# Reworking the on-chip lookup of the four picked tables: operand passes in the one-hot matmuls

A Trainium2 kernel in raw Bass, reviewed for correctness before it was run.

## The reference

~~~python
import numpy as np
import jax
import jax.numpy as jnp
def _softmax(x, axis=-1):
    return jax.nn.softmax(x, axis=axis)
def _gelu(x):
    return jax.nn.gelu(x, approximate=True)
def _silu(x):
    return jax.nn.silu(x)
def _sigmoid(x):
    return jax.nn.sigmoid(x)
def _layernorm(x, axis=-1, eps=1e-05):
    m = jnp.mean(x, axis=axis, keepdims=True)
    v = jnp.var(x, axis=axis, keepdims=True)
    return (x - m) / jnp.sqrt(v + eps)
def _scatter_add(tgt, idx, src, axis=0):
    return tgt.at[idx].add(src)
def _segment_sum(src, seg, n):
    return jax.ops.segment_sum(src, seg, n)
kernel_name = 'mk_dlrm_tower_d1_rec_r8_7775a5'
def setup_inputs(seed: int=0):
    np.random.seed(seed)
    _w = jnp.asarray
    def _rec_inputs():
        import jax
        import jax.numpy as jnp
        _tk = jax.random.key(seed)
        ids = jnp.stack([jax.random.randint(jax.random.fold_in(_tk, 200 + f), (512,), 0, v, jnp.int32) for f, v in enumerate([125000, 12500, 12500, 12500, 1250, 1250, 1250, 1250, 1000, 12500, 1000, 1000, 1000, 1250, 12500, 1250, 1000, 1250, 1250, 12500, 12500, 12500, 1000, 1000, 1000, 1000])], axis=1)
        tbl_0 = 0.05 * jax.random.normal(jax.random.fold_in(_tk, 500 + 0), (125000, 128), jnp.float32)
        tbl_1 = 0.05 * jax.random.normal(jax.random.fold_in(_tk, 500 + 1), (12500, 128), jnp.float32)
        tbl_2 = 0.05 * jax.random.normal(jax.random.fold_in(_tk, 500 + 2), (12500, 128), jnp.float32)
        tbl_3 = 0.05 * jax.random.normal(jax.random.fold_in(_tk, 500 + 3), (12500, 128), jnp.float32)
        tbl_4 = 0.05 * jax.random.normal(jax.random.fold_in(_tk, 500 + 4), (1250, 128), jnp.float32)
        tbl_5 = 0.05 * jax.random.normal(jax.random.fold_in(_tk, 500 + 5), (1250, 128), jnp.float32)
        tbl_6 = 0.05 * jax.random.normal(jax.random.fold_in(_tk, 500 + 6), (1250, 128), jnp.float32)
        tbl_7 = 0.05 * jax.random.normal(jax.random.fold_in(_tk, 500 + 7), (1250, 128), jnp.float32)
        tbl_8 = 0.05 * jax.random.normal(jax.random.fold_in(_tk, 500 + 8), (1000, 128), jnp.float32)
        tbl_9 = 0.05 * jax.random.normal(jax.random.fold_in(_tk, 500 + 9), (12500, 128), jnp.float32)
        tbl_10 = 0.05 * jax.random.normal(jax.random.fold_in(_tk, 500 + 10), (1000, 128), jnp.float32)
        tbl_11 = 0.05 * jax.random.normal(jax.random.fold_in(_tk, 500 + 11), (1000, 128), jnp.float32)
        tbl_12 = 0.05 * jax.random.normal(jax.random.fold_in(_tk, 500 + 12), (1000, 128), jnp.float32)
        tbl_13 = 0.05 * jax.random.normal(jax.random.fold_in(_tk, 500 + 13), (1250, 128), jnp.float32)
        tbl_14 = 0.05 * jax.random.normal(jax.random.fold_in(_tk, 500 + 14), (12500, 128), jnp.float32)
        tbl_15 = 0.05 * jax.random.normal(jax.random.fold_in(_tk, 500 + 15), (1250, 128), jnp.float32)
        tbl_16 = 0.05 * jax.random.normal(jax.random.fold_in(_tk, 500 + 16), (1000, 128), jnp.float32)
        tbl_17 = 0.05 * jax.random.normal(jax.random.fold_in(_tk, 500 + 17), (1250, 128), jnp.float32)
        tbl_18 = 0.05 * jax.random.normal(jax.random.fold_in(_tk, 500 + 18), (1250, 128), jnp.float32)
        tbl_19 = 0.05 * jax.random.normal(jax.random.fold_in(_tk, 500 + 19), (12500, 128), jnp.float32)
        tbl_20 = 0.05 * jax.random.normal(jax.random.fold_in(_tk, 500 + 20), (12500, 128), jnp.float32)
        tbl_21 = 0.05 * jax.random.normal(jax.random.fold_in(_tk, 500 + 21), (12500, 128), jnp.float32)
        tbl_22 = 0.05 * jax.random.normal(jax.random.fold_in(_tk, 500 + 22), (1000, 128), jnp.float32)
        tbl_23 = 0.05 * jax.random.normal(jax.random.fold_in(_tk, 500 + 23), (1000, 128), jnp.float32)
        tbl_24 = 0.05 * jax.random.normal(jax.random.fold_in(_tk, 500 + 24), (1000, 128), jnp.float32)
        tbl_25 = 0.05 * jax.random.normal(jax.random.fold_in(_tk, 500 + 25), (1000, 128), jnp.float32)
        _rk = jax.random.fold_in(_tk, 7)
        r_dense_features = -0.000520686 + 1.00062 * jax.random.normal(jax.random.fold_in(_rk, 101), (512, 128), jnp.float32)
        W_top1 = 0.0405887 * jax.random.normal(jax.random.fold_in(_tk, 801), (607, 512), jnp.float32)
        W_top2 = 0.0441942 * jax.random.normal(jax.random.fold_in(_tk, 802), (512, 256), jnp.float32)
        W_top3 = 0.0625 * jax.random.normal(jax.random.fold_in(_tk, 803), (256, 1), jnp.float32)
        b_top1 = jnp.zeros((512,), jnp.float32)
        b_top2 = jnp.zeros((256,), jnp.float32)
        return (r_dense_features, ids, tbl_0, tbl_1, tbl_2, tbl_3, tbl_4, tbl_5, tbl_6, tbl_7, tbl_8, tbl_9, tbl_10, tbl_11, tbl_12, tbl_13, tbl_14, tbl_15, tbl_16, tbl_17, tbl_18, tbl_19, tbl_20, tbl_21, tbl_22, tbl_23, tbl_24, tbl_25, W_top1, b_top1, W_top2, b_top2, W_top3)
    r_dense_features, ids, tbl_0, tbl_1, tbl_2, tbl_3, tbl_4, tbl_5, tbl_6, tbl_7, tbl_8, tbl_9, tbl_10, tbl_11, tbl_12, tbl_13, tbl_14, tbl_15, tbl_16, tbl_17, tbl_18, tbl_19, tbl_20, tbl_21, tbl_22, tbl_23, tbl_24, tbl_25, W_top1, b_top1, W_top2, b_top2, W_top3 = _rec_inputs()
    def _L0_rec_setup():
        import jax, jax.numpy as jnp
        import numpy as np
        F = 26
        key = jax.random.key(seed)
        k1, k2 = jax.random.split(key)
        B, D = (2048, 128)
        dense_features = jax.random.normal(k1, (B, D), dtype=jnp.float32)
        sparse_features = jax.random.normal(k2, (B, F, D), dtype=jnp.float32)
        return {'dense_features': dense_features, 'sparse_features': sparse_features}
    _L0_rec_all = _L0_rec_setup()
    _L0_rec_in = {k: v for k, v in _L0_rec_all.items() if k in ()}
    del _L0_rec_all
    return {'r_dense_features': r_dense_features, 'ids': ids, 'tbl_0': tbl_0, 'tbl_1': tbl_1, 'tbl_2': tbl_2, 'tbl_3': tbl_3, 'tbl_4': tbl_4, 'tbl_5': tbl_5, 'tbl_6': tbl_6, 'tbl_7': tbl_7, 'tbl_8': tbl_8, 'tbl_9': tbl_9, 'tbl_10': tbl_10, 'tbl_11': tbl_11, 'tbl_12': tbl_12, 'tbl_13': tbl_13, 'tbl_14': tbl_14, 'tbl_15': tbl_15, 'tbl_16': tbl_16, 'tbl_17': tbl_17, 'tbl_18': tbl_18, 'tbl_19': tbl_19, 'tbl_20': tbl_20, 'tbl_21': tbl_21, 'tbl_22': tbl_22, 'tbl_23': tbl_23, 'tbl_24': tbl_24, 'tbl_25': tbl_25, 'W_top1': W_top1, 'b_top1': b_top1, 'W_top2': W_top2, 'b_top2': b_top2, 'W_top3': W_top3}
def reference(r_dense_features, ids, tbl_0, tbl_1, tbl_2, tbl_3, tbl_4, tbl_5, tbl_6, tbl_7, tbl_8, tbl_9, tbl_10, tbl_11, tbl_12, tbl_13, tbl_14, tbl_15, tbl_16, tbl_17, tbl_18, tbl_19, tbl_20, tbl_21, tbl_22, tbl_23, tbl_24, tbl_25, W_top1, b_top1, W_top2, b_top2, W_top3):
    import jax
    import jax.numpy as jnp
    def _L0_rec_ref(dense_features, sparse_features):
        import jax, jax.numpy as jnp
        import numpy as np
        F = 26
        B, D = dense_features.shape
        combined = jnp.concatenate((dense_features[:, None, :], sparse_features), axis=1)
        interactions = jnp.einsum('bfd,bgd->bfg', combined, combined)
        iu, ju = jnp.triu_indices(F + 1, k=1)
        interactions_flat = interactions[:, iu, ju]
        return jnp.concatenate((dense_features, interactions_flat), axis=1)
    e = jnp.stack([tbl_0[ids[:, 0]], tbl_1[ids[:, 1]], tbl_2[ids[:, 2]], tbl_3[ids[:, 3]], tbl_4[ids[:, 4]], tbl_5[ids[:, 5]], tbl_6[ids[:, 6]], tbl_7[ids[:, 7]], tbl_8[ids[:, 8]], tbl_9[ids[:, 9]], tbl_10[ids[:, 10]], tbl_11[ids[:, 11]], tbl_12[ids[:, 12]], tbl_13[ids[:, 13]], tbl_14[ids[:, 14]], tbl_15[ids[:, 15]], tbl_16[ids[:, 16]], tbl_17[ids[:, 17]], tbl_18[ids[:, 18]], tbl_19[ids[:, 19]], tbl_20[ids[:, 20]], tbl_21[ids[:, 21]], tbl_22[ids[:, 22]], tbl_23[ids[:, 23]], tbl_24[ids[:, 24]], tbl_25[ids[:, 25]]], axis=1)
    z = _L0_rec_ref(r_dense_features, e)
    z = z.reshape(z.shape[0], -1)
    h = jnp.concatenate([z, r_dense_features], axis=1)
    h = jnp.maximum(h @ W_top1 + b_top1, 0.0)
    h = jnp.maximum(h @ W_top2 + b_top2, 0.0)
    y = h @ W_top3
    return y
_drawn_inputs = setup_inputs
def setup_inputs(seed=0):
    import zlib
    import numpy as np
    out = dict(_drawn_inputs(seed))
    spreads = {'b_top1': (0.0, 0.1), 'b_top2': (0.0, 0.1)}
    factors = {}
    for name, (base, spread) in spreads.items():
        noise = np.random.default_rng([zlib.crc32(name.encode()), seed]).standard_normal(out[name].shape)
        drawn = base * np.exp(spread * noise) if base else spread * noise
        out[name] = jnp.asarray(drawn.astype(out[name].dtype))
    for name, factor in factors.items():
        out[name] = (out[name] * factor).astype(out[name].dtype)
    return out
~~~

## The kernel before

This version passed the check below.

~~~python
import concourse.bass as bass
from concourse import mybir
from contextlib import ExitStack
BATCH = 512
DIM = 128
TABLES = 26
FEATS = TABLES + 1
ROWS = 128
TILES = BATCH // ROWS
HID1, HID2 = 512, 256
PAIRS = FEATS * (FEATS - 1) // 2
PICKED = [8, 10, 11, 12]
PICKS = len(PICKED)
PICK_VOCAB = 1000
PICK_CHUNKS = 8
PICK_PARTS = PICK_VOCAB // PICK_CHUNKS
PIECES = 2
GATHERED = [i for i in range(TABLES) if i not in PICKED]
FIXED = 1 + PICKS
SLOTS = [0] + [i + 1 for i in PICKED] + [i + 1 for i in GATHERED]
RING = 4
GROUP_SIZES = [4, 4, 4, 4, 2, 2, 1, 1]
GROUPS = [range(sum(GROUP_SIZES[:g]), sum(GROUP_SIZES[:g + 1])) for g in range(len(GROUP_SIZES))]
PAIR_ROWS = FEATS - 1
BUNCH = 16
BUNCHES = ROWS // BUNCH
USES = len(GROUPS) + BUNCHES
assert sum(GROUP_SIZES) == len(GATHERED) and USES % RING == 0 and len(GROUPS) % RING == 0
GROUPS_AFTER_PICK = [(0, 1), (2,), (3,), (4, 5, 6, 7)]
QUADS, QUAD = 4, 32
CHUNKS = -(-PAIR_ROWS // QUADS)
H1_TILES = HID1 // 128
H2_TILES = HID2 // 128
def dlrm_tower(nc, dense, ids, ids_picked, tables, w_dense, w_pairs, b1, w2, b2, w3, out):
    fp32 = mybir.dt.float32
    fp32r = mybir.dt.float32r
    i32 = mybir.dt.int32
    ALU = mybir.AluOpType
    ACT = mybir.ActivationFunctionType
    ctx = ExitStack()
    with ctx:
        def sb(name, shape, dt=fp32):
            return ctx.enter_context(nc.sbuf_tensor(name, shape, dt))
        def bank(name):
            return ctx.enter_context(nc.psum_tensor(name, [128, 512], fp32))
        def sem(name):
            return ctx.enter_context(nc.semaphore(name))
        idx = sb("idx", [ROWS, TILES, TABLES], i32)
        emb = sb("emb", [ROWS, len(GATHERED), DIM])
        dense_sb = sb("dense_sb", [ROWS, TILES, DIM])
        fixedT = sb("fixedT", [DIM, FIXED, BATCH])
        embT = sb("embT", [DIM, ROWS, FEATS])
        pick_ids = sb("pick_ids", [PICK_PARTS, PICKS, BATCH], i32)
        vocab = sb("vocab", [PICK_PARTS, PICK_CHUNKS])
        one_hot = [sb(f"one_hot{b}", [PICK_PARTS, PICK_CHUNKS, BATCH], fp32r) for b in range(2)]
        table = sb("table", [PICK_PARTS, PICKS, PICK_CHUNKS * DIM])
        high = [sb(f"high{b}", [PICK_PARTS, PICK_CHUNKS * DIM], fp32r) for b in range(2)]
        low = [sb(f"low{b}", [PICK_PARTS, PICK_CHUNKS * DIM], fp32r) for b in range(2)]
        z = sb("z", [128, CHUNKS, ROWS])
        h1 = sb("h1", [128, H1_TILES, ROWS])
        h2 = sb("h2", [128, H2_TILES, ROWS])
        y = sb("y", [1, BATCH])
        wd_in2 = sb("wd_in2", [DIM, 2, HID1])
        wd_sb = sb("wd_sb", [DIM, HID1])
        wp_sb = sb("wp_sb", [128, CHUNKS, HID1])
        w2_sb = sb("w2_sb", [128, H1_TILES, HID2])
        w3_sb = sb("w3_sb", [128, H2_TILES])
        b1_sb = sb("b1_sb", [128, H1_TILES])
        b2_sb = sb("b2_sb", [128, H2_TILES])
        ident = sb("ident", [128, 128])
        ring = [bank(f"ring{b}") for b in range(RING)]
        ps_h1 = [bank(f"ps_h1{b}") for b in range(2)]
        ps_h2 = [bank(f"ps_h2{m}") for m in range(H2_TILES)]
        ps_y = ps_h2[0][0:1, ROWS:2 * ROWS]
        ps_pick = ps_h2
        ps_dense = ps_h1[0]
        idx0_in = sem("idx0_in")
        idx_in = sem("idx_in")
        dense_in = sem("dense_in")
        pick_ids_in = [sem(f"pick_ids_in{i}") for i in range(PICKS)]
        table_in = [sem(f"table_in{i}") for i in range(PICKS)]
        gathered = [sem(f"gathered{g}") for g in range(len(GROUPS))]
        wd_in = sem("wd_in")
        wp_in = sem("wp_in")
        w2_in = sem("w2_in")
        small_in = sem("small_in")
        ident_clear = sem("ident_clear")
        ident_ready = sem("ident_ready")
        vocab_ready = sem("vocab_ready")
        z_clear = sem("z_clear")
        wd_ready = sem("wd_ready")
        high_ready = sem("high_ready")
        low_ready = sem("low_ready")
        one_hot_ready = sem("one_hot_ready")
        picked = sem("picked")
        dense_turned = sem("dense_turned")
        pick_out = sem("pick_out")
        dense_out = sem("dense_out")
        fixed_placed = sem("fixed_placed")
        filled = sem("filled")
        emptied = [sem(f"emptied{b}") for b in range(RING)]
        h1_sum = sem("h1_sum")
        h1_ready = [sem(f"h1_ready{b}") for b in range(2)]
        h2_sum = sem("h2_sum")
        h2_ready = sem("h2_ready")
        y_sum = sem("y_sum")
        y_ready = sem("y_ready")
        out_done = sem("out_done")
        block = ctx.enter_context(nc.Block())
        def group_use(t, g):
            return t * USES + g
        def bunch_use(t, i):
            return t * USES + len(GROUPS) + i
        def copy_group(eng, copy, t, g):
            eng.wait_ge(filled, group_use(t, g) + 1)
            k = len(GROUPS[g])
            src = ring[g % RING][:, 0:k * ROWS].rearrange("p (f s) -> p s f", f=k)
            first = FIXED + GROUPS[g][0]
            copy(embT[:, :, first:first + k], src).then_inc(emptied[g % RING], 1)
        def copy_bunch(eng, copy, t, i):
            eng.wait_ge(filled, bunch_use(t, i) + 1)
            src = ring[i % RING][0:PAIR_ROWS, 0:BUNCH * PAIR_ROWS].rearrange("p (s g) -> p g s", g=PAIR_ROWS)
            for j in range(QUADS):
                cols = src[:, j::QUADS, :]
                last = copy(z[QUAD * j:QUAD * j + PAIR_ROWS, 0:cols.shape[1], i * BUNCH:(i + 1) * BUNCH], cols)
            last.then_inc(emptied[i % RING], 1)
        @block.sync
        def _(sp):
            ids_v = ids.rearrange("(t p) f -> p t f", p=ROWS)
            sp.dma_start(idx[:, 0, :], ids_v[:, 0, :]).then_inc(idx0_in, 16)
            for i in range(PICKS):
                sp.dma_start(pick_ids[:, i, :], ids_picked[i:i + 1, :].to_broadcast([PICK_PARTS, BATCH])
                             ).then_inc(pick_ids_in[i], 16)
                if i == 0:
                    sp.dma_start(dense_sb[:, :, :], dense.rearrange("(t p) d -> p t d", p=ROWS)
                                 ).then_inc(dense_in, 16)
                else:
                    sp.dma_start(table[:, i, :], tables[PICKED[i]].rearrange("(p c) d -> p (c d)", c=PICK_CHUNKS)
                                 ).then_inc(table_in[i], 16)
            sp.dma_start(idx[:, 1:TILES, :], ids_v[:, 1:TILES, :]).then_inc(idx_in, 16)
            sp.dma_start(wd_in2[:, :, :], w_dense).then_inc(wd_in, 16)
            sp.dma_start(wp_sb[:, :, :], w_pairs).then_inc(wp_in, 16)
            sp.dma_start(w2_sb[:, :, :], w2.rearrange("(k p) n -> p k n", p=128)).then_inc(w2_in, 16)
            sp.dma_start(w3_sb[:, :], w3).then_inc(small_in, 16)
            sp.dma_start(b1_sb[:, :], b1).then_inc(small_in, 16)
            sp.dma_start(b2_sb[:, :], b2).then_inc(small_in, 16)
            sp.wait_ge(y_ready, TILES)
            sp.dma_start(out.rearrange("b o -> o b"), y[:, :]).then_inc(out_done, 16)
            sp.wait_ge(out_done, 16)
        @block.gpsimd
        def _(pool):
            nc.gpsimd.memset(ident[:, :], 0.0).then_inc(ident_clear, 1)
            nc.gpsimd.iota(vocab[:, :], [[1, PICK_CHUNKS]], base=0, channel_multiplier=PICK_CHUNKS,
                           allow_small_or_imprecise_dtypes=True).then_inc(vocab_ready, 1)
            pool.wait_ge(ident_clear, 1)
            nc.gpsimd.affine_select(out=ident[:, :], in_=ident[:, :], compare_op=ALU.not_equal, fill=1.0,
                                    base=0, pattern=[[-1, 128]], channel_multiplier=1).then_inc(ident_ready, 1)
            pool.wait_ge(idx0_in, 16)
            for t in range(TILES):
                if t == 1:
                    pool.wait_ge(idx_in, 16)
                for g, feats in enumerate(GROUPS):
                    if t:
                        pool.wait_ge(filled, group_use(t - 1, g) + 1)
                    for k in feats:
                        i = GATHERED[k]
                        pool.indirect_dma_start(emb[:, k, :], None, tables[i],
                                                bass.IndirectOffsetOnAxis(idx[:, t, i:i + 1], 0)
                                                ).then_inc(gathered[g], 16)
        @block.tensor
        def _(pe):
            def transpose_group(t, g):
                if not (isinstance(t, int) and t == 0):
                    pe.wait_ge(gathered[g], (t + 1) * (16 * len(GROUPS[g])))
                    pe.wait_ge(emptied[g % RING], t * (USES // RING) + g // RING)
                else:
                    pe.wait_ge(gathered[g], 16 * len(GROUPS[g]))
                    if g >= RING:
                        pe.wait_ge(emptied[g % RING], g // RING)
                for n, k in enumerate(GROUPS[g]):
                    last = nc.tensor.transpose(ring[g % RING][:, n * ROWS:(n + 1) * ROWS], emb[:, k, :], ident[:, :])
                last.then_inc(filled, 1)
            def pick_table(i):
                pe.wait_ge(high_ready, i + 1)
                if i >= 2:
                    pe.wait_ge(pick_out, i - 1)
                for n, part in enumerate((high[i % 2], low[i % 2])):
                    if n:
                        pe.wait_ge(low_ready, i + 1)
                    for c in range(PICK_CHUNKS):
                        if n == 0:
                            pe.wait_ge(one_hot_ready, i * PICK_CHUNKS + c + 1)
                        last = nc.tensor.matmul(ps_pick[i % 2][:, :], part[:, c * DIM:(c + 1) * DIM],
                                                one_hot[i % 2][:, c, :], start=(c == 0 and n == 0),
                                                stop=(c == PICK_CHUNKS - 1 and n == 1))
                last.then_inc(picked, 1)
            def pair_products(t):
                pe.wait_ge(fixed_placed, t + 1)
                for b in range(RING):
                    pe.wait_ge(emptied[b], bunch_use(t, b) // RING if isinstance(t, int)
                               else t * (USES // RING) + len(GROUPS) // RING)
                for i in range(BUNCHES):
                    if i >= RING:
                        pe.wait_ge(emptied[i % RING], t * (USES // RING) + (len(GROUPS) + i) // RING)
                    for n in range(BUNCH):
                        s = i * BUNCH + n
                        last = nc.tensor.matmul(ring[i % RING][0:PAIR_ROWS, n * PAIR_ROWS:(n + 1) * PAIR_ROWS],
                                                embT[:, s, 0:PAIR_ROWS], embT[:, s, 1:FEATS], start=True, stop=True)
                    last.then_inc(filled, 1)
            def h1_out(n):
                return ps_h1[n // 2][:, (n % 2) * ROWS:(n % 2 + 1) * ROWS]
            def layer1_dense(t):
                pe.wait_ge(fixed_placed, t + 1)
                for n in range(H1_TILES):
                    nc.tensor.matmul(h1_out(n), wd_sb[:, n * 128:(n + 1) * 128], embT[:, :, 0],
                                     start=(n % 2 == 0), stop=False, skip_group_check=True)
            def layer1_pairs(t):
                for b in range(RING):
                    pe.wait_ge(emptied[b], (t + 1) * (USES // RING))
                for n in range(H1_TILES):
                    for q in range(CHUNKS):
                        last = nc.tensor.matmul(h1_out(n), wp_sb[:, q, n * 128:(n + 1) * 128], z[:, q, :],
                                                start=False, stop=(q == CHUNKS - 1), skip_group_check=True)
                    if n % 2:
                        last.then_inc(h1_sum, 1)
            def layer2(t):
                for b in range(2):
                    pe.wait_ge(h1_ready[b], t + 1)
                for m in range(H2_TILES):
                    for k in range(H1_TILES):
                        last = nc.tensor.matmul(ps_h2[m][:, 0:ROWS], w2_sb[:, k, m * 128:(m + 1) * 128], h1[:, k, :],
                                                start=(k == 0), stop=(k == H1_TILES - 1))
                    last.then_inc(h2_sum, 1)
            def layer3(t):
                pe.wait_ge(h2_ready, (t + 1) * H2_TILES)
                for k in range(H2_TILES):
                    last = nc.tensor.matmul(ps_y, w3_sb[:, k:k + 1], h2[:, k, :],
                                            start=(k == 0), stop=(k == H2_TILES - 1))
                last.then_inc(y_sum, 1)
            pe.wait_ge(ident_ready, 1)
            pe.wait_ge(dense_in, 16)
            for t in range(TILES):
                last = nc.tensor.transpose(ps_dense[:, t * ROWS:(t + 1) * ROWS], dense_sb[:, t, :], ident[:, :])
            last.then_inc(dense_turned, 1)
            for i in range(PICKS):
                pick_table(i)
                for g in GROUPS_AFTER_PICK[i]:
                    transpose_group(0, g)
            pe.wait_ge(wd_ready, 1)
            pe.wait_ge(wp_in, 16)
            pe.wait_ge(w2_in, 16)
            pe.wait_ge(small_in, 48)
            pe.wait_ge(dense_out, 1)
            layer1_dense(0)
            with pe.Fori(0, TILES - 1) as t:
                pair_products(t)
                for g in (0, 1):
                    transpose_group(t + 1, g)
                layer1_pairs(t)
                for g in (2, 3):
                    transpose_group(t + 1, g)
                layer2(t)
                for g in (4, 5):
                    transpose_group(t + 1, g)
                layer1_dense(t + 1)
                layer3(t)
                for g in (6, 7):
                    transpose_group(t + 1, g)
            pair_products(TILES - 1)
            layer1_pairs(TILES - 1)
            layer2(TILES - 1)
            layer3(TILES - 1)
        @block.vector
        def _(dve):
            dve.wait_ge(vocab_ready, 1)
            for i in range(PICKS):
                dve.wait_ge(pick_ids_in[i], 16)
                if i >= 2:
                    dve.wait_ge(picked, i - 1)
                for c in range(PICK_CHUNKS):
                    nc.vector.tensor_scalar(one_hot[i % 2][:, c, :], pick_ids[:, i, :], vocab[:, c:c + 1], None,
                                            ALU.is_equal).then_inc(one_hot_ready, 1)
                dve.wait_ge(high_ready, i + 1)
                nc.vector.tensor_tensor(low[i % 2][:, :], table[:, i, :], high[i % 2][:, :].bitcast(fp32),
                                        ALU.subtract).then_inc(low_ready, 1)
                if i == 1:
                    nc.vector.memset(z[:, :, :], 0.0).then_inc(z_clear, 1)
                if i:
                    for g in GROUPS_AFTER_PICK[i - 1]:
                        if g % 2 == 0:
                            copy_group(dve, nc.vector.tensor_copy, 0, g)
            dve.wait_ge(wd_in, 16)
            nc.vector.tensor_tensor(wd_sb[:, :], wd_in2[:, 0, :], wd_in2[:, 1, :], ALU.add).then_inc(wd_ready, 1)
            for g in GROUPS_AFTER_PICK[PICKS - 1]:
                if g % 2 == 0:
                    copy_group(dve, nc.vector.tensor_copy, 0, g)
            dve.wait_ge(z_clear, 1)
            dve.wait_ge(small_in, 48)
            def activate_h1(t):
                dve.wait_ge(h1_sum, t * 2 + 1)
                for n in (0, 1):
                    last = nc.vector.tensor_scalar(h1[:, n, :], ps_h1[0][:, n * ROWS:(n + 1) * ROWS],
                                                   b1_sb[:, n:n + 1], 0.0, ALU.add, ALU.max)
                last.then_inc(h1_ready[0], 1)
            def activate_h2(t):
                dve.wait_ge(h2_sum, t * H2_TILES + 1)
                nc.vector.tensor_scalar(h2[:, 0, :], ps_h2[0][:, 0:ROWS], b2_sb[:, 0:1], 0.0,
                                        ALU.add, ALU.max).then_inc(h2_ready, 1)
            def keep_y(t):
                dve.wait_ge(y_sum, t + 1)
                to = y[:, bass.ds(t * ROWS, ROWS)]
                nc.vector.tensor_copy(to, ps_y).then_inc(y_ready, 1)
            with dve.Fori(0, TILES - 1) as t:
                for i in range(0, BUNCHES, 2):
                    copy_bunch(dve, nc.vector.tensor_copy, t, i)
                copy_group(dve, nc.vector.tensor_copy, t + 1, 0)
                activate_h1(t)
                copy_group(dve, nc.vector.tensor_copy, t + 1, 2)
                activate_h2(t)
                copy_group(dve, nc.vector.tensor_copy, t + 1, 4)
                keep_y(t)
                copy_group(dve, nc.vector.tensor_copy, t + 1, 6)
            for i in range(0, BUNCHES, 2):
                copy_bunch(dve, nc.vector.tensor_copy, TILES - 1, i)
            activate_h1(TILES - 1)
            activate_h2(TILES - 1)
            keep_y(TILES - 1)
        @block.scalar
        def _(act):
            act.dma_start(table[:, 0, :], tables[PICKED[0]].rearrange("(p c) d -> p (c d)", c=PICK_CHUNKS)
                          ).then_inc(table_in[0], 16)
            def copy_pick(i):
                act.wait_ge(picked, i + 1)
                nc.scalar.copy(fixedT[:, 1 + i, :], ps_pick[i % 2][:, :]).then_inc(pick_out, 1)
            def place_fixed(t):
                nc.scalar.copy(embT[:, :, 0:FIXED],
                               fixedT[:, :, bass.ds(t * ROWS, ROWS)].rearrange("p f s -> p s f")
                               ).then_inc(fixed_placed, 1)
            for i in range(PICKS):
                act.wait_ge(table_in[i], 16)
                if i >= 2:
                    act.wait_ge(picked, i - 1)
                nc.scalar.copy(high[i % 2][:, :], table[:, i, :]).then_inc(high_ready, 1)
                if i == 1:
                    act.wait_ge(dense_turned, 1)
                    nc.scalar.copy(fixedT[:, 0, :], ps_dense[:, :]).then_inc(dense_out, 1)
                if i >= 1:
                    copy_pick(i - 1)
                    for g in GROUPS_AFTER_PICK[i - 1]:
                        if g % 2:
                            copy_group(act, nc.scalar.copy, 0, g)
            copy_pick(PICKS - 1)
            act.wait_ge(pick_out, PICKS)
            act.wait_ge(dense_out, 1)
            place_fixed(0)
            for g in GROUPS_AFTER_PICK[PICKS - 1]:
                if g % 2:
                    copy_group(act, nc.scalar.copy, 0, g)
            act.wait_ge(z_clear, 1)
            act.wait_ge(small_in, 48)
            def activate_h1(t):
                act.wait_ge(h1_sum, t * 2 + 2)
                for n in (2, 3):
                    last = nc.scalar.activation(h1[:, n, :], ps_h1[1][:, (n - 2) * ROWS:(n - 1) * ROWS],
                                                ACT.Relu, bias=b1_sb[:, n:n + 1])
                last.then_inc(h1_ready[1], 1)
            def activate_h2(t):
                act.wait_ge(h2_sum, t * H2_TILES + 2)
                nc.scalar.activation(h2[:, 1, :], ps_h2[1][:, 0:ROWS], ACT.Relu,
                                     bias=b2_sb[:, 1:2]).then_inc(h2_ready, 1)
            with act.Fori(0, TILES - 1) as t:
                for i in range(1, BUNCHES, 2):
                    copy_bunch(act, nc.scalar.copy, t, i)
                act.wait_ge(filled, group_use(t + 1, 0) + 1)
                place_fixed(t + 1)
                copy_group(act, nc.scalar.copy, t + 1, 1)
                activate_h1(t)
                copy_group(act, nc.scalar.copy, t + 1, 3)
                activate_h2(t)
                copy_group(act, nc.scalar.copy, t + 1, 5)
                copy_group(act, nc.scalar.copy, t + 1, 7)
            for i in range(1, BUNCHES, 2):
                copy_bunch(act, nc.scalar.copy, TILES - 1, i)
            activate_h1(TILES - 1)
            activate_h2(TILES - 1)
def lay_out(inputs):
    import numpy as np
    arrays = {"dense": inputs["r_dense_features"], "ids": inputs["ids"]}
    arrays["ids_picked"] = np.asarray(inputs["ids"])[:, PICKED].T
    for i in range(TABLES):
        arrays[f"tbl_{i}"] = inputs[f"tbl_{i}"]
    w1 = np.asarray(inputs["W_top1"])
    arrays["w_dense"] = np.stack([w1[:DIM], w1[DIM + PAIRS:]], axis=1)
    w_pairs = np.zeros((128, CHUNKS, HID1), w1.dtype)
    row = DIM
    for a in range(FEATS):
        for b in range(a + 1, FEATS):
            f, g = sorted((SLOTS.index(a), SLOTS.index(b)))
            q, j = divmod(g - 1, QUADS)
            w_pairs[QUAD * j + f, q] = w1[row]
            row += 1
    arrays["w_pairs"] = w_pairs
    arrays["b1"] = np.asarray(inputs["b_top1"]).reshape(H1_TILES, 128).T
    arrays["w2"] = inputs["W_top2"]
    arrays["b2"] = np.asarray(inputs["b_top2"]).reshape(H2_TILES, 128).T
    arrays["w3"] = np.asarray(inputs["W_top3"]).reshape(H2_TILES, 128).T
    return {name: np.ascontiguousarray(a) for name, a in arrays.items()}
def kernel(**inputs):
    import concourse.bacc as _bacc
    from concourse import mybir as _mybir
    from concourse.bass_utils import run_bass_kernel_spmd as _run
    nc = _bacc.Bacc("TRN2", target_bir_lowering=False, num_devices=1)
    arrays = lay_out(inputs)
    ap = {name: nc.dram_tensor(f"in_{name}", a.shape, _mybir.dt.from_np(a.dtype), kind="ExternalInput").ap()
          for name, a in arrays.items()}
    out = nc.dram_tensor("out_y", (BATCH, 1), _mybir.dt.float32, kind="ExternalOutput").ap()
    dlrm_tower(nc, ap["dense"], ap["ids"], ap["ids_picked"], [ap[f"tbl_{i}"] for i in range(TABLES)], ap["w_dense"], ap["w_pairs"],
               ap["b1"], ap["w2"], ap["b2"], ap["w3"], out)
    r = _run(nc, [{f"in_{name}": a for name, a in arrays.items()}], core_ids=[0])
    return r.results[0]["out_y"]
~~~

## The change

The four picked 1000-row tables are looked up on the TensorEngine by multiplying a one-hot matrix with the table, whose parts `high` and `low` the kernel holds in fp32r. The change runs that product in one pass of eight matmuls over the rounded `high` part instead of sixteen over `high` and `low`. The accumulation group now closes on the last chunk of the single pass. This halves the TensorEngine work of the pick phase, at the precision of one fp32r operand for 4 of the 26 embeddings.

~~~diff
--- before.py
+++ after.py
@@ -183,17 +183,17 @@
             def pick_table(i):
                 pe.wait_ge(high_ready, i + 1)
                 if i >= 2:
                     pe.wait_ge(pick_out, i - 1)
-                for n, part in enumerate((high[i % 2], low[i % 2])):
+                for n, part in enumerate((high[i % 2], high[i % 2])[:1]):
                     if n:
                         pe.wait_ge(low_ready, i + 1)
                     for c in range(PICK_CHUNKS):
                         if n == 0:
                             pe.wait_ge(one_hot_ready, i * PICK_CHUNKS + c + 1)
                         last = nc.tensor.matmul(ps_pick[i % 2][:, :], part[:, c * DIM:(c + 1) * DIM],
                                                 one_hot[i % 2][:, c, :], start=(c == 0 and n == 0),
-                                                stop=(c == PICK_CHUNKS - 1 and n == 1))
+                                                stop=(c == PICK_CHUNKS - 1 and n == 0))
                 last.then_inc(picked, 1)
             def pair_products(t):
                 pe.wait_ge(fixed_placed, t + 1)
                 for b in range(RING):
~~~

## The check

The check is the build for the chip, then a run in the instruction-level simulator with its race detector on. The run must end, and the outputs must be finite and agree with the reference within bounds. The ways it can end:

A. it passes
B. a data race: two accesses to the same memory (SBUF, PSUM or DRAM) that nothing orders, a PSUM bank conflict among them
C. a semaphore race: a wait that different increments can meet, or an increment or clear that is not ordered with a wait and can change what the wait sees
D. deadlock or hang: instructions wait on each other for ever, whether the build finds the cycle, the simulator stops, or the run times out
E. NaN or inf turns up in an output or on the way
F. wrong values: finite, but they differ from the reference by more than the check allows
G. a read of memory that was never written or still holds another tile's data, or an access out of bounds
H. the build refuses the kernel: no space, an operand or instruction that the hardware rules do not allow, or a check of the builder such as low-precision accumulation
I. the chip stops the program with an error

## The review, before the run

**What changed.** `enumerate((high[i % 2], high[i % 2])[:1])` yields only n = 0. Each pick issues 8 matmuls, and `pe.wait_ge(low_ready, i + 1)` is never emitted. The vector block is unchanged: it still computes `low[i % 2]` from `table` and `high[i % 2]`, and still increments `low_ready`.

**PSUM group: safe.** `start` is set at c = 0 and `stop` at c = 7. Reuse of `ps_pick[i % 2]` is held by `pe.wait_ge(pick_out, i - 1)`.

**`one_hot`: safe.** The matmuls wait for `i * 8 + c + 1`. DVE overwrites the buffer for i = 2, 3 only after `picked >= i - 1`, and PE was its only reader.

**`high`: least trust.** This buffer has two readers, PE and DVE. ACT refills it with `nc.scalar.copy(high[i % 2][:, :], table[:, i, :])`, guarded for i >= 2 only by `act.wait_ge(picked, i - 1)`.

In the old code `picked` also covered DVE's read. PE waited on `low_ready` before the second pass, so `picked` could not rise until the subtraction had finished. That link is gone.

Trace `high[0]`:
- DVE at i = 0 issues eight one-hot compares, reaching `one_hot_ready` = 8. It then waits for `high_ready >= 1` and starts the subtraction that reads `high[0]`.
- PE's `pick_table(0)` needs `high_ready >= 1` and `one_hot_ready >= 8`. Both hold before the subtraction is complete, or even issued. `picked` becomes 1.
- ACT writes `high[1]`, waits `dense_turned`, waits `picked >= 1` in `copy_pick(0)`, and waits `filled >= 2` for group 1. At i = 2 it waits `table_in[2]` and `picked >= 1`, then writes `high[0]`.

Other possible orderings do not help. `dense_turned` comes from PE transposes of the dense input. `filled >= 2` comes from transposes of groups 0 and 1, which at t = 0 wait only on `gathered` and have no `emptied` wait because g < RING. None of these follows DVE's first subtraction.

`high[1]` has the same hole. ACT at i = 3 needs `picked >= 2`, which implies `one_hot_ready >= 16`. That covers subtraction 0 by DVE's program order, but not subtraction 1, which follows compare 16. `copy_pick(1)` adds only the same `picked >= 2`, and group 2 is copied by DVE, not ACT.

The subtraction covers 1024 fp32 elements per partition, about 1.2 µs by the Trainium skill's "VectorE: DVE Perf Modes". Gather latency probably keeps the overwrite later in practice, but that is timing and not order. The skill's "Trainium Architecture — The Big Picture" says engines run independently and only semaphores order them. A detector that follows semaphore order should report the DVE read against the ACT write.

**`low`.** Nothing reads it now, so a disturbed `low` cannot change the output. The two writes of `low[0]` (i = 0 and i = 2) lost their semaphore chain as well. They remain in one engine's program order, but no wait orders them.

**Semaphore counts.** `low_ready` gets four increments and no wait, which cannot block. `high_ready`, `one_hot_ready`, `picked` and `pick_out` keep their counts, and `picked` still rises once per pick. No deadlock appears, and the `Fori` bodies are untouched.

**Later reuse.** `layer2` reuses the `ps_pick` banks after `pair_products`, which waits `fixed_placed`. That in turn follows `act.wait_ge(pick_out, PICKS)`.

**Build and reads.** Shapes and fp32r operands are as before, and `high` is written before it is read. No NaN source appears.

**Numerics.** Four embeddings lose their fp32r residual. Only pair features touching them change, and the dense features, of order 1, are exact beside embeddings of scale 0.05. The output error should be small, though a tight bound could still reject it. The comparison would come after a race report in any case.

Chances: A 9%, B 78%, C 1%, D 1%, E 0.5%, F 9%, G 0.5%, H 0.5%, I 0.5%.

Forecast: B

## The result

The version failed with a data race.

~~~text
RaceCondition: Single-core race (core 0)
WRITE(high0) without proper synchronization with prior op READ(high0) which is DVE instruction #9, but this WRITE is only synchronized with DVE instructions through #8.
Prior Instruction I-940 : DVE TensorTensor wait:S[high_ready]>=1 out=[dt.float32r@low0_set:[[1024, 125], [1, 1024]]] in=[dt.float32@table_set:[[4096, 125], [1, 1024]], dt.float32@high0_set:[[1024, 125], [1, 1024]]] op=AluOpType.subtract  update:S[low_ready]++1
Current Instruction I-1105 : ACT TensorCopy wait:S[picked]>=1 out=[dt.float32r@high0_set:[[1024, 125], [1, 1024]]] in=[dt.float32@table_set+2048:[[4096, 125], [1, 1024]]]  update:S[high_ready]++1
~~~

## The repair

A later version passed the same check. Against the failing version:

~~~diff
--- before.py
+++ after.py
@@ -9,7 +9,7 @@
 TILES = BATCH // ROWS
 HID1, HID2 = 512, 256
 PAIRS = FEATS * (FEATS - 1) // 2
-PICKED = [8, 10, 11, 12]
+PICKED = [8, 10, 11, 12, 16]
 PICKS = len(PICKED)
 PICK_VOCAB = 1000
 PICK_CHUNKS = 8
@@ -19,14 +19,14 @@
 FIXED = 1 + PICKS
 SLOTS = [0] + [i + 1 for i in PICKED] + [i + 1 for i in GATHERED]
 RING = 4
-GROUP_SIZES = [4, 4, 4, 4, 2, 2, 1, 1]
+GROUP_SIZES = [4, 4, 4, 3, 2, 2, 1, 1]
 GROUPS = [range(sum(GROUP_SIZES[:g]), sum(GROUP_SIZES[:g + 1])) for g in range(len(GROUP_SIZES))]
 PAIR_ROWS = FEATS - 1
 BUNCH = 16
 BUNCHES = ROWS // BUNCH
 USES = len(GROUPS) + BUNCHES
 assert sum(GROUP_SIZES) == len(GATHERED) and USES % RING == 0 and len(GROUPS) % RING == 0
-GROUPS_AFTER_PICK = [(0, 1), (2,), (3,), (4, 5, 6, 7)]
+GROUPS_AFTER_PICK = [(), (0,), (1, 2), (3,), (4, 5, 6, 7)]
 QUADS, QUAD = 4, 32
 CHUNKS = -(-PAIR_ROWS // QUADS)
 H1_TILES = HID1 // 128
@@ -102,7 +102,7 @@
         h1_sum = sem("h1_sum")
         h1_ready = [sem(f"h1_ready{b}") for b in range(2)]
         h2_sum = sem("h2_sum")
-        h2_ready = sem("h2_ready")
+        h2_ready = [sem(f"h2_ready{k}") for k in range(H2_TILES)]
         y_sum = sem("y_sum")
         y_ready = sem("y_ready")
         out_done = sem("out_done")
@@ -129,17 +129,21 @@
             ids_v = ids.rearrange("(t p) f -> p t f", p=ROWS)
             sp.dma_start(idx[:, 0, :], ids_v[:, 0, :]).then_inc(idx0_in, 16)
             for i in range(PICKS):
-                sp.dma_start(pick_ids[:, i, :], ids_picked[i:i + 1, :].to_broadcast([PICK_PARTS, BATCH])
-                             ).then_inc(pick_ids_in[i], 16)
-                if i == 0:
+                if i >= 2:
+                    sp.wait_ge(high_ready, i - 1)
+                if i:
+                    sp.dma_start(pick_ids[:, i, :], ids_picked[i:i + 1, :].to_broadcast([PICK_PARTS, BATCH])
+                                 ).then_inc(pick_ids_in[i], 16)
+                    sp.dma_start(table[:, i, :], tables[PICKED[i]].rearrange("(p c) d -> p (c d)", c=PICK_CHUNKS)
+                                 ).then_inc(table_in[i], 16)
+                else:
                     sp.dma_start(dense_sb[:, :, :], dense.rearrange("(t p) d -> p t d", p=ROWS)
                                  ).then_inc(dense_in, 16)
-                else:
-                    sp.dma_start(table[:, i, :], tables[PICKED[i]].rearrange("(p c) d -> p (c d)", c=PICK_CHUNKS)
-                                 ).then_inc(table_in[i], 16)
             sp.dma_start(idx[:, 1:TILES, :], ids_v[:, 1:TILES, :]).then_inc(idx_in, 16)
             sp.dma_start(wd_in2[:, :, :], w_dense).then_inc(wd_in, 16)
-            sp.dma_start(wp_sb[:, :, :], w_pairs).then_inc(wp_in, 16)
+            sp.wait_ge(high_ready, PICKS - 1)
+            for q in range(CHUNKS):
+                sp.dma_start(wp_sb[:, q, :], w_pairs[:, q, :]).then_inc(wp_in, 16)
             sp.dma_start(w2_sb[:, :, :], w2.rearrange("(k p) n -> p k n", p=128)).then_inc(w2_in, 16)
             sp.dma_start(w3_sb[:, :], w3).then_inc(small_in, 16)
             sp.dma_start(b1_sb[:, :], b1).then_inc(small_in, 16)
@@ -155,6 +159,7 @@
             pool.wait_ge(ident_clear, 1)
             nc.gpsimd.affine_select(out=ident[:, :], in_=ident[:, :], compare_op=ALU.not_equal, fill=1.0,
                                     base=0, pattern=[[-1, 128]], channel_multiplier=1).then_inc(ident_ready, 1)
+            nc.gpsimd.memset(z[:, :, :], 0.0).then_inc(z_clear, 1)
             pool.wait_ge(idx0_in, 16)
             for t in range(TILES):
                 if t == 1:
@@ -184,7 +189,7 @@
                 pe.wait_ge(high_ready, i + 1)
                 if i >= 2:
                     pe.wait_ge(pick_out, i - 1)
-                for n, part in enumerate((high[i % 2], high[i % 2])[:1]):
+                for n, part in enumerate((high[i % 2], low[i % 2])):
                     if n:
                         pe.wait_ge(low_ready, i + 1)
                     for c in range(PICK_CHUNKS):
@@ -192,7 +197,7 @@
                             pe.wait_ge(one_hot_ready, i * PICK_CHUNKS + c + 1)
                         last = nc.tensor.matmul(ps_pick[i % 2][:, :], part[:, c * DIM:(c + 1) * DIM],
                                                 one_hot[i % 2][:, c, :], start=(c == 0 and n == 0),
-                                                stop=(c == PICK_CHUNKS - 1 and n == 0))
+                                                stop=(c == PICK_CHUNKS - 1 and n == 1))
                 last.then_inc(picked, 1)
             def pair_products(t):
                 pe.wait_ge(fixed_placed, t + 1)
@@ -226,14 +231,15 @@
             def layer2(t):
                 for b in range(2):
                     pe.wait_ge(h1_ready[b], t + 1)
-                for m in range(H2_TILES):
-                    for k in range(H1_TILES):
-                        last = nc.tensor.matmul(ps_h2[m][:, 0:ROWS], w2_sb[:, k, m * 128:(m + 1) * 128], h1[:, k, :],
-                                                start=(k == 0), stop=(k == H1_TILES - 1))
-                    last.then_inc(h2_sum, 1)
+                    for m in range(H2_TILES):
+                        for k in (2 * b, 2 * b + 1):
+                            last = nc.tensor.matmul(ps_h2[m][:, 0:ROWS], w2_sb[:, k, m * 128:(m + 1) * 128],
+                                                    h1[:, k, :], start=(k == 0), stop=(k == H1_TILES - 1))
+                        if b:
+                            last.then_inc(h2_sum, 1)
             def layer3(t):
-                pe.wait_ge(h2_ready, (t + 1) * H2_TILES)
                 for k in range(H2_TILES):
+                    pe.wait_ge(h2_ready[k], t + 1)
                     last = nc.tensor.matmul(ps_y, w3_sb[:, k:k + 1], h2[:, k, :],
                                             start=(k == 0), stop=(k == H2_TILES - 1))
                 last.then_inc(y_sum, 1)
@@ -247,7 +253,7 @@
                 for g in GROUPS_AFTER_PICK[i]:
                     transpose_group(0, g)
             pe.wait_ge(wd_ready, 1)
-            pe.wait_ge(wp_in, 16)
+            pe.wait_ge(wp_in, 16 * CHUNKS)
             pe.wait_ge(w2_in, 16)
             pe.wait_ge(small_in, 48)
             pe.wait_ge(dense_out, 1)
@@ -283,8 +289,6 @@
                 dve.wait_ge(high_ready, i + 1)
                 nc.vector.tensor_tensor(low[i % 2][:, :], table[:, i, :], high[i % 2][:, :].bitcast(fp32),
                                         ALU.subtract).then_inc(low_ready, 1)
-                if i == 1:
-                    nc.vector.memset(z[:, :, :], 0.0).then_inc(z_clear, 1)
                 if i:
                     for g in GROUPS_AFTER_PICK[i - 1]:
                         if g % 2 == 0:
@@ -305,7 +309,7 @@
             def activate_h2(t):
                 dve.wait_ge(h2_sum, t * H2_TILES + 1)
                 nc.vector.tensor_scalar(h2[:, 0, :], ps_h2[0][:, 0:ROWS], b2_sb[:, 0:1], 0.0,
-                                        ALU.add, ALU.max).then_inc(h2_ready, 1)
+                                        ALU.add, ALU.max).then_inc(h2_ready[0], 1)
             def keep_y(t):
                 dve.wait_ge(y_sum, t + 1)
                 to = y[:, bass.ds(t * ROWS, ROWS)]
@@ -327,6 +331,8 @@
             keep_y(TILES - 1)
         @block.scalar
         def _(act):
+            act.dma_start(pick_ids[:, 0, :], ids_picked[0:1, :].to_broadcast([PICK_PARTS, BATCH])
+                          ).then_inc(pick_ids_in[0], 16)
             act.dma_start(table[:, 0, :], tables[PICKED[0]].rearrange("(p c) d -> p (c d)", c=PICK_CHUNKS)
                           ).then_inc(table_in[0], 16)
             def copy_pick(i):
@@ -367,7 +373,7 @@
             def activate_h2(t):
                 act.wait_ge(h2_sum, t * H2_TILES + 2)
                 nc.scalar.activation(h2[:, 1, :], ps_h2[1][:, 0:ROWS], ACT.Relu,
-                                     bias=b2_sb[:, 1:2]).then_inc(h2_ready, 1)
+                                     bias=b2_sb[:, 1:2]).then_inc(h2_ready[1], 1)
             with act.Fori(0, TILES - 1) as t:
                 for i in range(1, BUNCHES, 2):
                     copy_bunch(act, nc.scalar.copy, t, i)
~~~

## Which parts matter

Each of these was run through the same check:

- only the part of the repair at lines 12 to 22 (from `PICKED = [8, 10, 11, 12]`) of the failing version: was refused by the build ("IndexError: list index out of range /   line 417, in kernel: dlrm_tower(nc, ap["dense"], ap["ids"], ap["ids_picked"], [ap[f"tbl_{i}"] for i in range(TABLES)], ap["w_dense"], ap["w_pairs"], /   line 170, in dlrm_tower: @block.tensor")
- only the part of the repair at lines 132 to 187 (from `sp.dma_start(pick_ids[:, i, :], ids_picked[i:i + 1, :].to_broadcast([P`) of the failing version: deadlocked ("DeadlockException: Deadlock detected! / simulate(): machine quiescent with 54 timeline(s) still parked — deadlock: /   core 0 I-1145: parked on SemWait { wait: SyncWait { sync_type: semaphore, id: 131, ant_name: Some("picked"), wait_mode: sem_ge_imm, wait_value: Some(1), wait_reg: None }, receive_overhead_ns: 8 }")
- the repair without its part at lines 12 to 22 (from `PICKED = [8, 10, 11, 12]`) of the failing version: deadlocked ("DeadlockException: Deadlock detected! / simulate(): machine quiescent with 13 timeline(s) still parked — deadlock: /   core 0 I-1025: parked on SemWait { wait: SyncWait { sync_type: semaphore, id: 136, ant_name: Some("filled"), wait_mode: sem_ge_reg, wait_value: None, wait_reg: Some("DVE_tmp_1022") }, receive_overhead_ns: 7 }")
- the repair without its part at lines 29 to 105 (from `GROUPS_AFTER_PICK = [(0, 1), (2,), (3,), (4, 5, 6, 7)]`) of the failing version: was refused by the build ("IndexError: list index out of range /   line 423, in kernel: dlrm_tower(nc, ap["dense"], ap["ids"], ap["ids_picked"], [ap[f"tbl_{i}"] for i in range(TABLES)], ap["w_dense"], ap["w_pairs"], /   line 175, in dlrm_tower: @block.tensor")
- the repair without its part at lines 132 to 187 (from `sp.dma_start(pick_ids[:, i, :], ids_picked[i:i + 1, :].to_broadcast([P`) of the failing version: failed with a data race ("RaceCondition: Single-core race (core 0) / WRITE(pick_ids) without proper synchronization with prior op WRITE(pick_ids) that updates pick_ids_in0 to 16, but this WRITE only waited on pick_ids_in0 >= 0. Both are SDMA packets (numbered per (queue, engine) ring, over the whole run, in the order their producers registered them): prior is packets on HWDGE queue of Activation (qActDynamicHW) engines 0,1,2,3,4 (#0 on engine 0); current is packets on HWDGE queue of SP (qSPDynamicHW) engines 0,1,2,3,4 (#1 on engine 0): different DMA queues, and nothing but a wait")
- the repair without its part at lines 250 to 287 (from `pe.wait_ge(wp_in, 16)`) of the failing version: failed with a data race ("RaceCondition: Single-core race (core 0) / WRITE(z) without proper synchronization with prior op WRITE(z) which is Pool instruction #9, but this WRITE is only synchronized with Pool instructions through #7. / Prior Instruction I-90 :  PL Memset out=[dt.float32@z_set:[[896, 128], [1, 896]]] mode=Const constant=0  update:S[z_clear]++1")

## Why

**The fault.** The changed line `for n, part in enumerate((high[i % 2], high[i % 2])[:1]):` makes only n = 0. The guarded line `if n: pe.wait_ge(low_ready, i + 1)` is therefore never emitted. The vector block was left alone. It still reads `high[i % 2]` in the subtraction that fills `low[i % 2]`.

In the old kernel one chain protected that read:
- DVE's subtraction raised `low_ready`.
- PE waited for `low_ready` before its second pass.
- PE's last matmul raised `picked`.
- ACT waited `picked >= i - 1` before refilling `high[i % 2]`.

With the second link gone, `picked` no longer shows that the subtraction has finished.

**The message, counted out.** On DVE, trip i = 0 holds eight compares, instructions #1 to #8, and then the subtraction, #9. PE's `pick_table(0)` waits for `high_ready >= 1` and `one_hot_ready` up to 8, then raises `picked` to 1. So `picked >= 1` covers DVE through #8 only.

The refused write reads `table_set+2048`, which is 2 × 1024 elements, so it is ACT's trip i = 2. Its wait is `S[picked]>=1`. ACT's earlier waits come from PE matmuls and transposes and from DMAs, and none of them follows #9. "READ(high0) which is DVE instruction #9" against "only synchronized with DVE instructions through #8" is this gap.

By the same count `high1` is open at i = 3: `picked >= 2` reaches DVE #17, and the second subtraction is #18. The run stopped before reporting it.

**What cures it.** The repair restores `(high[i % 2], low[i % 2])`, which brings back the `low_ready` wait, and `n == 1` in `stop`. This is a true ordering edge: subtraction, `low_ready`, PE's second pass, `picked`, ACT's refill. The clearest evidence is the kernel before the change. It differs from the failing one in exactly these two lines, and it passed. The `for` line carries the ordering. The `stop` line only matches the group's end to it.

**What the part runs show.** None isolates the two lines.
- Lines 132 to 187 alone hold the `for` line, but they also remove SP's load of `pick_ids[:, 0, :]`. DVE's wait on `pick_ids_in[0]` is never met. PE then lacks `one_hot_ready`, so `picked` stays 0 and waits on it park.
- Without that part, SP and ACT both load `pick_ids[:, 0, :]`, and that race is reported first.
- Lines 12 to 22 alone, or the repair without lines 29 to 105, give five picks and a four-entry `GROUPS_AFTER_PICK`, hence the IndexError.
- Without lines 12 to 22, four picks meet a five-entry list, so groups 4 to 7 of tile 0 are never transposed. In code order PE's `pair_products` then waits for `emptied` to reach 2, which those groups' copies would have supplied. DVE's first loop copy waits for `filled`, which PE's bunches would raise.
- Without lines 250 to 287, Pool and DVE both clear `z`.

These runs show that the repair's parts depend on one another. By the code, the fifth pick, the new group sizes, the split `h2_ready`, the DMA order with its new `high_ready` waits, the split `wp_sb` load, the Pool memset of `z` and the reordered `layer2` do not put DVE's read of `high0` before ACT's refill.

**Keeping one pass (not run).** Since nothing would read `low`, DVE's subtraction can be deleted, which removes the unordered reader. Alternatively ACT can wait `low_ready >= i - 1` before the refill.

**Not settled.** No comparison of values is shown for the single pass, so whether four embeddings without their residual stay within bounds is unknown.

## On a chip

By the code, the outputs of this version would not be harmed by this race: an early refill could only spoil `low`, which nothing reads any more, while PE's reads of `high` are still ordered by `picked`. The unordered access itself is real, since the Trainium skill's "Trainium Architecture — The Big Picture" says engines run in parallel unless a semaphore orders them, and it would matter if `low` were read again without that order being restored. No chip run is shown.

## The review in hindsight

The review was right, in cause and in buffer. The deciding step was to ask what `picked` had stood for: "In the old code `picked` also covered DVE's read", because PE used to wait on `low_ready` before its second pass.

It then listed the other waits that ACT passes between writing `high[1]` and refilling `high[0]`, namely `dense_turned`, `filled >= 2` and `table_in[2]`, and showed that the first two do not follow DVE's first subtraction. The third comes from an SP load that is issued without any wait, so it does not follow it either. The tool names the same pair: DVE's subtraction at i = 0 and ACT's copy at i = 2 under `picked >= 1`.

Its second hole, on `high[1]` at i = 3, stands by the same count, though the run ended before it could be reported. The remark that gather latency probably delays the overwrite is a guess that no run tests, and the review rightly rested nothing on it. It noted that a spoiled `low` cannot change the output and still forecast a race, which was the right way to separate wrong values from missing order.

## What to carry to other kernels

When a pass or a consumer is removed, list the waits that go with it, and for each one ask which later buffer reuse depended on it through another semaphore. A producer left in place with a dead output still reads its inputs, and those reads must be ordered against the next overwrite. Check this by counting which instruction of each reader the overwriting engine's wait actually covers: here `picked >= 1` reached DVE #8 while the read was #9. The result of the raced read was used by nothing, and the race failed the check all the same.
